# Finer one-hot groups, ping-pong PSUM for the layer-2 table phase, and reordered start-up work on ScalarE and VectorE

A Trainium2 kernel in raw Bass, reviewed for correctness before it was run.

## The reference

~~~python
import numpy as np
import jax
import jax.numpy as jnp
def _softmax(x, axis=-1):
    return jax.nn.softmax(x, axis=axis)
def _gelu(x):
    return jax.nn.gelu(x, approximate=True)
def _silu(x):
    return jax.nn.silu(x)
def _sigmoid(x):
    return jax.nn.sigmoid(x)
def _layernorm(x, axis=-1, eps=1e-05):
    m = jnp.mean(x, axis=axis, keepdims=True)
    v = jnp.var(x, axis=axis, keepdims=True)
    return (x - m) / jnp.sqrt(v + eps)
def _scatter_add(tgt, idx, src, axis=0):
    return tgt.at[idx].add(src)
def _segment_sum(src, seg, n):
    return jax.ops.segment_sum(src, seg, n)
kernel_name = 'mk_gnn_preln_d2_gnn_r32_f59db1'
def setup_inputs(seed: int=0):
    np.random.seed(seed)
    _w = jnp.asarray
    def _rec_inputs():
        import jax
        import jax.numpy as jnp
        _gk = jax.random.key(seed)
        x = -0.0001006 + 1 * jax.random.normal(jax.random.fold_in(_gk, 1), (3125, 48), jnp.float32)
        _s = jax.random.randint(jax.random.fold_in(_gk, 2), (50000,), 0, 3125, jnp.int32)
        _d = jax.random.randint(jax.random.fold_in(_gk, 3), (50000,), 0, 3125, jnp.int32)
        _loop = jnp.arange(3125, dtype=jnp.int32)
        src = jnp.concatenate([_s, _d, _loop])
        dst = jnp.concatenate([_d, _s, _loop])
        _o = jnp.argsort(dst, stable=True)
        src = src[_o]
        dst = dst[_o]
        edge_attr_48 = -4.21973e-05 + 0.999841 * jax.random.normal(jax.random.fold_in(_gk, 12), (103125, 48), jnp.float32)
        return (x, src, dst, edge_attr_48)
    x, src, dst, edge_attr_48 = _rec_inputs()
    def _L0_gnn_setup():
        import jax, jax.numpy as jnp
        import numpy as np
        N_NODES = 3125
        N_EDGES = 50000
        D_FEAT = 48
        key = jax.random.key(seed)
        k1, k2, k3, k4 = jax.random.split(key, 4)
        node_feat = jax.random.normal(k1, (N_NODES, D_FEAT), dtype=jnp.float32)
        edge_feat = jax.random.normal(k2, (N_EDGES, D_FEAT), dtype=jnp.float32)
        src = jax.random.randint(k3, (N_EDGES,), 0, N_NODES, dtype=jnp.int32)
        dst = jax.random.randint(k4, (N_EDGES,), 0, N_NODES, dtype=jnp.int32)
        eps = jnp.zeros((1,), dtype=jnp.float32)
        return {'node_feat': node_feat, 'edge_feat': edge_feat, 'src': src, 'dst': dst, 'eps': eps}
    _L0_gnn_all = _L0_gnn_setup()
    _L0_gnn_in = {k: v for k, v in _L0_gnn_all.items() if k in ('eps',)}
    del _L0_gnn_all
    def _L1_gnn_setup():
        import jax, jax.numpy as jnp
        import numpy as np
        N_NODES = 3125
        N_EDGES = 50000
        IN_FEAT = 48
        OUT_FEAT = 48
        key = jax.random.key(seed)
        k_h, k_src, k_dst, k_tw, k_tb, k_pw, k_pb = jax.random.split(key, 7)
        lim = 1.0 / np.sqrt(IN_FEAT)
        return {'h': jax.random.normal(k_h, (N_NODES, IN_FEAT), dtype=jnp.float32), 'theta_w': jax.random.uniform(k_tw, (OUT_FEAT, IN_FEAT), jnp.float32, -lim, lim), 'theta_b': jax.random.uniform(k_tb, (OUT_FEAT,), jnp.float32, -lim, lim), 'phi_w': jax.random.uniform(k_pw, (OUT_FEAT, IN_FEAT), jnp.float32, -lim, lim), 'phi_b': jax.random.uniform(k_pb, (OUT_FEAT,), jnp.float32, -lim, lim), 'src': jax.random.randint(k_src, (N_EDGES,), 0, N_NODES, dtype=jnp.int64), 'dst': jax.random.randint(k_dst, (N_EDGES,), 0, N_NODES, dtype=jnp.int64)}
    _L1_gnn_all = _L1_gnn_setup()
    _L1_gnn_in = {k: v for k, v in _L1_gnn_all.items() if k in ('theta_w', 'theta_b', 'phi_w', 'phi_b')}
    del _L1_gnn_all
    return {'x': x, 'src': src, 'dst': dst, 'edge_attr_48': edge_attr_48, 'L0_gnn_eps': _L0_gnn_in['eps'], 'L1_gnn_theta_w': _L1_gnn_in['theta_w'], 'L1_gnn_theta_b': _L1_gnn_in['theta_b'], 'L1_gnn_phi_w': _L1_gnn_in['phi_w'], 'L1_gnn_phi_b': _L1_gnn_in['phi_b']}
def reference(x, src, dst, edge_attr_48, L0_gnn_eps, L1_gnn_theta_w, L1_gnn_theta_b, L1_gnn_phi_w, L1_gnn_phi_b):
    import jax
    import jax.numpy as jnp
    def _L0_gnn_ref(node_feat, edge_feat, src, dst, eps):
        import jax, jax.numpy as jnp
        import numpy as np
        N_NODES = 3125
        N_EDGES = 50000
        D_FEAT = 48
        m = jax.nn.relu(node_feat[src] + edge_feat)
        neigh = jax.ops.segment_sum(m, dst, num_segments=N_NODES)
        return (1.0 + eps[0]) * node_feat + neigh
    def _L1_gnn_ref(h, theta_w, theta_b, phi_w, phi_b, src, dst):
        import jax, jax.numpy as jnp
        import numpy as np
        N_NODES = 3125
        N_EDGES = 50000
        IN_FEAT = 48
        OUT_FEAT = 48
        phi_all = h @ phi_w.T + phi_b
        diff = h[dst] - h[src]
        e = diff @ theta_w.T + theta_b + phi_all[src]
        out = jax.ops.segment_max(e, dst, num_segments=N_NODES)
        out = jnp.where(jnp.isneginf(out), 0.0, out)
        return out
    h = jnp.maximum(_layernorm(x, axis=-1), 0.0)
    x = x + _L0_gnn_ref(h, edge_attr_48, src, dst, L0_gnn_eps)
    h = jnp.maximum(_layernorm(x, axis=-1), 0.0)
    x = x + _L1_gnn_ref(h, L1_gnn_theta_w, L1_gnn_theta_b, L1_gnn_phi_w, L1_gnn_phi_b, src, dst)
    return x
_drawn_inputs = setup_inputs
def setup_inputs(seed=0):
    import zlib
    import numpy as np
    out = dict(_drawn_inputs(seed))
    spreads = {}
    factors = {'L1_gnn_theta_w': 3.64, 'L1_gnn_theta_b': 8.0, 'L1_gnn_phi_w': 4.336, 'L1_gnn_phi_b': 8.0}
    for name, (base, spread) in spreads.items():
        noise = np.random.default_rng([zlib.crc32(name.encode()), seed]).standard_normal(out[name].shape)
        drawn = base * np.exp(spread * noise) if base else spread * noise
        out[name] = jnp.asarray(drawn.astype(out[name].dtype))
    for name, factor in factors.items():
        out[name] = (out[name] * factor).astype(out[name].dtype)
    return out
~~~

## The kernel before

This version passed the check below.

Parts that the change does not touch are left out, as marked.

~~~python
from contextlib import ExitStack
import concourse.bass as bass
from concourse import mybir
P = 128
ALU = mybir.AluOpType
ACT = mybir.ActivationFunctionType
F32 = mybir.dt.float32
F16 = mybir.dt.float16
BF16 = mybir.dt.bfloat16
I32 = mybir.dt.int32
AX_X = mybir.AxisListType.X
BIG = 3.0e38
LN_EPS = 1e-5
def gnn_two_layer_kernel(nc, x, src, src_cols, dst, edge_attr, eps, theta_t, theta_b, phi_t, phi_b, out):
    N, D = x.shape
    E = src.shape[0]
    COLS = -(-E // P)
    LAST = E - (P - 1) * COLS
    T = 31
    CHUNKS = COLS // T
    PAIRS = CHUNKS // 2
    A = -(-N // P)
    NT = N - (A - 1) * P
    FULL = (LAST // T) // 2
    assert COLS == CHUNKS * T and CHUNKS == 2 * PAIRS and FULL == PAIRS - 1 and 0 < LAST < COLS
    PB = 8
    TBL = 4
    Q = ((12, 12), (12, 12))
    G = tuple(tuple(T - q for q in pair) for pair in Q)
    QMAX = max(q for pair in Q for q in pair)
    SPLITS = 3
    H = -(-A // 2)
    BANK = 4
    BANKS = 3
    def odd_rows(q):
        return q // (q & -q)
    assert all(odd_rows(q) > 1 for pair in Q for q in pair) and QMAX <= BANK * BANKS and H * P <= 2048
    FIRST = [(0, H - H % 2), (H - H % 2, A)]
    WHOLE = A // PB * PB
    NODES = [(a, a + PB) for a in range(0, WHOLE - PB, PB)]
    NODES += [(a, min(a + TBL, A)) for a in range(WHOLE - PB, A, TBL)]
    GROUPS = [(0, 5), (5, 9), (9, H)]
    NG = len(GROUPS)
    assert 2 * GROUPS[0][1] <= FIRST[0][1]
    CENTRE = N // 2
    assert N - CENTRE <= 2048
    HALF = COLS // 2
    A2 = 2 * H
    assert A <= CHUNKS <= A2
    table_d = [nc.dram_tensor(f"table{L}_d", (A * P, D), F32) for L in range(2)]
    key_d = nc.dram_tensor("key_d", (COLS * P,), F16)
    scan_d = [nc.dram_tensor(f"scan{L}_d", (P * COLS, D), F32) for L in range(2)]
    with ExitStack() as ctx:
        def sb(name, shape, dt=F32):
            return ctx.enter_context(nc.sbuf_tensor(name, shape, dt))
        def psum(name, shape):
            return ctx.enter_context(nc.psum_tensor(name, shape, F32))
        def sem(name):
            return ctx.enter_context(nc.semaphore(name))
        dst_i = sb("dst_i", [P, COLS], I32)
        src_i = sb("src_i", [P, COLS], I32)
        same = sb("same", [P, COLS])
        dst_c = sb("dst_c", [P, COLS], F16)
# ... lines 64 to 77 left out
        cen = sb("cen", [P, 2 * H, D])
        hid = sb("hid", [P, 2 * H, D])
        val = sb("val", [P, A, D])
        atab = sb("atab", [P, 2 * H, D])
        nstat = sb("nstat", [P, 4, A])
        hT = [sb(f"hT{g}", [65, PB * P]) for g in range(2)]
        wcat = sb("wcat", [65, 2 * D])
        eps_t = sb("eps_t", [P, 1])
        rowsel = sb("rowsel", [P, A2 * P], F16)
        fixsel = sb("fixsel", [P, A2 * P])
        iota_f = sb("iota_f", [P, P])
        pidx = sb("pidx", [P, 1])
        ident = sb("ident", [P, P])
        shift = sb("shift", [P, P])
        wrap = sb("wrap", [P, P])
# ... lines 93 to 99 left out
        cum = sb("cum", [P, A])
        scratch = sb("scratch", [P, A])
        has = sb("has", [P, A])
        end_i = sb("end_i", [P, A], I32)
        edge_i = sb("edge_i", [P, 4], I32)
        edge = sb("edge", [P, 4])
        flag = sb("flag", [P, 8])
        through = [sb(f"through{L}", [P, D]) for L in range(2)]
        throughT = [sb(f"throughT{L}", [D, P]) for L in range(2)]
        trail = sb("trail", [P, D])
        trailT = sb("trailT", [D, P])
        carryT = sb("carryT", [D, P + 1])
        carry = sb("carry", [P, D + 1])
        fixpen = sb("fixpen", [P, A])
        banks = psum("banks", [P, 8, 512])
        ps_gat = [banks[:, BANKS * s:BANKS * (s + 1), :] for s in range(2)]
        ps_row, ps_small = banks[:, 6, :], banks[:, 7, :]
        ps_fix, ps_hT, ps_tab = banks[:, 0:4, :], banks[:, 4:6, :], banks[:, 6:8, :]
        edges_in = sem("edges_in")
        x_in = [sem(f"x_in{g}") for g in range(2)]
        cols_in = sem("cols_in")
        key_out = sem("key_out")
        key_in = [[sem(f"key_in{L}{s}") for s in range(2)] for L in range(2)]
        small_in = sem("small_in")
        w_in = sem("w_in")
        attr_in = [sem(f"attr_in{s}") for s in range(2)]
        table_out = [sem(f"table_out{L}") for L in range(2)]
        gathered = [[sem(f"gathered{L}{s}") for s in range(2)] for L in range(2)]
        stored = [[sem(f"stored{L}{s}") for s in range(2)] for L in range(2)]
        ends_in = [[sem(f"ends_in{L}{g}") for g in range(len(NODES))] for L in range(2)]
        out_done = sem("out_done")
        pads_set = sem("pads_set")
        iota_done = sem("iota_done")
        numbers_done = sem("numbers_done")
        flags_ready = sem("flags_ready")
        keep_set = sem("keep_set")
        consts_ready = sem("consts_ready")
        var_ready = sem("var_ready")
        std_ready = sem("std_ready")
        table_ready = [sem(f"table_ready{L}") for L in range(2)]
        idx_ready = [sem(f"idx_ready{L}") for L in range(2)]
        summed = [sem(f"summed{L}") for L in range(2)]
# ... lines 142 to 166 left out
        hT_mm = sem("hT_mm")
        hT_copied = sem("hT_copied")
        tab_mm = sem("tab_mm")
        tab_copied = sem("tab_copied")
        out_ready = sem("out_ready")
        chunk_begun = sem("chunk_begun")
        dve_step = sem("dve_step")
        blocks_ready = sem("blocks_ready")
        masks_ready = sem("masks_ready")
        hT_set = sem("hT_set")
        block = ctx.enter_context(nc.Block())
        dst_rows = dst[0:(P - 1) * COLS].rearrange("(p t) -> p t", p=P - 1)
        attr_head = edge_attr[0:(P - 1) * COLS, :].rearrange("(p t) f -> p (t f)", p=P - 1)
        attr_full = bass.AP(edge_attr.tensor, 0, [[COLS * D, P], [1, LAST * D]])
        def full_cols(v):
            return bass.AP(v.tensor, 0, [[COLS, P], [1, LAST]])
        def scan_rows(L):
            return scan_d[L].ap().rearrange("(p t) f -> p (t f)", p=P)
# ... lines 185 to 190 left out
        def pair_view(tile, a, b):
            return tile[:, a:b + b % 2, :].rearrange("p (h z) f -> p h (z f)", z=2)
        block_i = msg[:].rearrange("p f t -> p (f t)").bitcast(I32)[:, 0:COLS]
        @block.sync
        def _(sp):
# ... lines 196 to 202 left out
            for tile, v in ((src_i, src), (dst_i, dst)):
                head = v[0:(P - 1) * COLS].rearrange("(p t) -> p t", p=P - 1)
                sp.dma_start(tile[:, 0:LAST], full_cols(v)).then_inc(edges_in, 16)
                sp.dma_start(tile[0:P - 1, LAST:COLS], head[:, LAST:COLS]).then_inc(edges_in, 16)
                if tile is src_i:
                    sp.wait_ge(keys_made, 1)
# ... lines 209 to 222 left out
            with nc.allow_non_contiguous_dma(reason="one dst of each row"):
# ... lines 224 to 228 left out
                sp.dma_start(edge_i[P - 2:P - 1, 3:4], last_first).then_inc(small_in, 16)
            sp.dma_start(wcat[0:D, 0:D], phi_t).then_inc(w_in, 16)
            sp.dma_start(wcat[0:D, D:2 * D], theta_t).then_inc(w_in, 16)
            sp.dma_start(wcat[64:65, 0:D], phi_b.rearrange("(a b) -> a b", a=1)).then_inc(w_in, 16)
            sp.dma_start(wcat[64:65, D:2 * D], theta_b.rearrange("(a b) -> a b", a=1)).then_inc(w_in, 16)
            def store_chunk(L, i, s):
                sp.wait_ge(unpacked[L], 2 * i + s + 1)
                sp.dma_start(scan_rows(L)[:, bass.ds((2 * i + s) * T * D, T * D)],
                             rows[s][:].rearrange("p t f -> p (t f)")).then_inc(stored[L][s], 16)
            def store_table(L, tile, a, b, n):
                sp.wait_ge(table_ready[L], n)
                sp.dma_start(table_d[L].ap().rearrange("(a b) f -> b a f", b=P)[:, a:b, :], tile[:, a:b, :]).then_inc(table_out[L], 16)
            def next_key(L, i, s):
# ... lines 242 to 273 left out
            for s in range(2):
                store_chunk(1, PAIRS - 1, s)
            for g, (a, b) in enumerate(NODES):
                sp.wait_ge(out_ready, g + 1)
                if a < A - 1:
                    e = min(b, A - 1)
                    sp.dma_start(node_rows(out)[:, a:e, :], val[:, a:e, :]).then_inc(out_done, 16)
                if b == A:
                    sp.dma_start(out[(A - 1) * P:N, :], val[0:NT, A - 1, :]).then_inc(out_done, 16)
            sp.wait_ge(out_done, 16 * (sum(a < A - 1 for a, _ in NODES) + 1))
        @block.gpsimd
        def _(pool):
            nc.gpsimd.iota(pidx[:], [[0, 1]], base=0, channel_multiplier=1, allow_small_or_imprecise_dtypes=True)
            nc.gpsimd.iota(iota_f[:], [[1, P]], base=0, channel_multiplier=0, allow_small_or_imprecise_dtypes=True)
            nc.gpsimd.iota(node[:], [[P, A2]], base=0, channel_multiplier=1, allow_small_or_imprecise_dtypes=True
                           ).then_inc(iota_done, 1)
            nc.gpsimd.iota(fixsel[:], [[1, A2 * P]], base=0, channel_multiplier=0, allow_small_or_imprecise_dtypes=True
                           ).then_inc(numbers_done, 1)
            for g in range(2):
                nc.gpsimd.memset(hT[g][:], 0.0).then_inc(hT_set, 1)
                pool.wait_ge(hT_set, 2 * g + 1)
                nc.gpsimd.memset(hT[g][64:65, :], 1.0).then_inc(hT_set, 1)
                pool.wait_ge(hT_set, 2 * g + 2)
            pool.wait_ge(blocks_ready, 1)
            nc.gpsimd.tensor_copy(mask[:, :, 1], block_i)
            nc.gpsimd.tensor_scalar(mask[:, :, 0], block_i, -1.0, 1.0, ALU.mult, ALU.add).then_inc(masks_ready, 1)
            def gather_chunk(L, i, s):
                pool.wait_ge(idx_ready[L], 2 * i + s + 1)
                pool.sem_inc(chunk_begun, 1)
                to = gat[s] if L == 0 else attr[s]
                for t in range(G[L][s]):
                    nc.gpsimd.indirect_dma_start(
# ... lines 306 to 308 left out
            for L in range(2):
                pool.wait_ge(table_out[L], 16 * len((FIRST, NODES)[L]))
                with pool.Fori(0, PAIRS) as i:
                    for s in range(2):
# ... lines 313 to 316 left out
                if L == 1:
                    pool.wait_ge(hid_ready, len(NODES))
                for g, (a0, a1) in enumerate(NODES):
                    for a in range(a0, a1):
                        nc.gpsimd.indirect_dma_start(
# ... lines 322 to 325 left out
        def _(act):
            def load_idx(L, i, s):
                nc.scalar.copy(idx[s][:, 0:G[L][s]], src_i[:, bass.ds((2 * i + s) * T, G[L][s])]).then_inc(idx_ready[L], 1)
            def rebase_key(L, i, s):
                act.wait_ge(key_in[L][s], 16 * (i + 1))
                nc.scalar.activation(key_view(L, s), keyraw[s][:, 0:Q[L][s] * P].rearrange("p (r c) -> p r c", r=odd_rows(Q[L][s])),
                                     ACT.Identity, bias=negj[:]).then_inc(key_ready[L], 1)
            def root(n, a, b):
                act.wait_ge(var_ready, n)
                nc.scalar.activation(nstat[:, 3, a:b], nstat[:, 2, a:b], ACT.Sqrt).then_inc(std_ready, 1)
            def cast_part(L, g, n, tile, a, b):
                if n:
                    act.wait_ge(rest_ready[L][n - 1], g + 1)
                nc.scalar.copy(parts[:, a // 2:-(-b // 2), n, :], pair_view(tile if n == 0 else atab, a, b)).then_inc(part_cast[L][n], 1)
            def count_row(k, half):
                act.wait_ge(row_mm, 2 * k + half + 1)
                if half == 0:
                    nc.scalar.copy(rowno[:, bass.ds(k, 1)], ps_row[:, HALF:HALF + 1])
                act.wait_ge(row_read, 2 * k + half + 1)
                nc.scalar.activation(signed[:], ps_row[:, 0:HALF], ACT.Sign, bias=node[:, bass.ds(k, 1)], scale=-1.0,
                                     accum_out=signs[:, half, bass.ds(k, 1)]).then_inc(row_read, 1)
            act.sem_inc(row_read, 1)
            act.wait_ge(edges_in, 64)
            for s in range(2):
                load_idx(0, 0, s)
            root(1, *FIRST[0])
            act.wait_ge(consts_ready, 1)
            rebase_key(0, 0, 0)
            root(2, *FIRST[1])
            for g, (a, b) in enumerate(FIRST):
                act.wait_ge(table_ready[0], g + 1)
                for n in range(SPLITS):
                    cast_part(0, g, n, hid, a, b)
            rebase_key(0, 0, 1)
            def rows_free(L, i):
                for s in range(2):
                    act.wait_ge(stored[L][s], 16 * (i + 1))
            def chunk(L, i, s, more):
                k = 2 * i + s
                nc.scalar.activation(keep[:, :, 1:T + 1], same[:, bass.ds(k * T, T)].unsqueeze(1).to_broadcast([P, D, T]), ACT.Copy,
                                     scale=(1.0, BIG)[L], bias=(0.0, -BIG)[L])
                if L == 0:
                    count_row(k, 0)
                act.wait_ge(summed[L], k + 1)
                if L == 1:
                    act.wait_ge(gathered[L][s], 16 * G[L][s] * (i + 1))
                if L == 0 and more:
                    load_idx(L, i + 1, s)
                nc.scalar.activation(msg[:, :, 1:T + 1].rearrange("p f t -> p t f"), attr[s][:],
                                     ACT.Relu if L == 0 else ACT.Copy).then_inc(msg_ready[L], 1)
                if L == 0:
                    count_row(k, 1)
                if more:
                    if L == 1:
                        act.wait_ge(msg_ready[L], k + 1)
                        load_idx(L, i + 1, s)
                    rebase_key(L, i + 1, s)
                act.wait_ge(scanned[L], k + 1)
                nc.scalar.copy(rows[s][:], state[s][:, :, 1:T + 1].rearrange("p f t -> p t f")).then_inc(unpacked[L], 1)
            def chunks(L):
                with act.Fori(0, PAIRS - 1) as i:
                    for s in range(2):
                        chunk(L, i, s, True)
                    rows_free(L, i)
                for s in range(2):
                    chunk(L, PAIRS - 1, s, False)
            act.wait_ge(flags_ready, 1)
            act.wait_ge(key_out, 16)
            chunks(0)
            for s in range(2):
                load_idx(1, 0, s)
                rebase_key(1, 0, s)
            root(3, *NODES[0])
            act.wait_ge(hT_set, 4)
            for g, (a, b) in enumerate(NODES):
                act.wait_ge(hT_mm, g + 1)
                nc.scalar.copy(hT[g % 2][0:D, 0:(b - a) * P].rearrange("f (k e) -> f k e", k=-(-(b - a) // TBL)),
                               ps_hT[0:D, 0:-(-(b - a) // TBL), 0:min(b - a, TBL) * P]).then_inc(hT_copied, 1)
                if g + 1 < len(NODES):
                    root(g + 4, *NODES[g + 1])
                act.wait_ge(tab_mm, g + 1)
                for z, tile in enumerate((cen, hid)):
                    n = min(b - a, TBL)
                    last_copy = nc.scalar.copy(
                        tile[:, a:b, :].rearrange("p (k a) f -> p k a f", a=n),
                        ps_tab[:, 0:(b - a) // n, 0:n * 2 * D].rearrange("p k (a c f) -> p k a c f", a=n, c=2)[:, :, :, z, :])
                last_copy.then_inc(table_ready[1], 1)
                act.wait_ge(table_ready[1], g + 1)
                cast_part(1, g, 0, cen, a, b)
            for n in range(1, SPLITS):
                for g, (a, b) in enumerate(NODES):
                    cast_part(1, g, n, cen, a, b)
            rows_free(0, PAIRS - 1)
            act.wait_ge(keep_set, 2)
            chunks(1)
        @block.vector
        def _(dve):
            steps = [0]
            def step(ins):
                steps[0] += 1
                ins.then_inc(dve_step, 1)
                dve.wait_ge(dve_step, steps[0])
            def over_features(v, n=A):
                return v.unsqueeze(2).to_broadcast([P, n, D])
            def layernorm_relu(n, a, b):
                x_, c, h = xin[:, a:b, :], cen[:, a:b, :], hid[:, a:b, :]
                total, mean, var, std = (nstat[:, j, a:b] for j in range(4))
                step(nc.vector.tensor_reduce(total, x_, AX_X, ALU.add))
# ... lines 434 to 441 left out
            def take_rest(L, g, n, tile, a, b):
                dve.wait_ge(part_cast[L][n], g + 1)
                v = pair_view(tile if n == 0 else atab, a, b)
                nc.vector.tensor_tensor(pair_view(atab, a, b), v, parts[:, a // 2:-(-b // 2), n, :], ALU.subtract).then_inc(rest_ready[L][n], 1)
            nc.vector.memset(src_i[:, LAST:COLS], 0)
            nc.vector.memset(dst_i[:, LAST:COLS], N)
            nc.vector.memset(wcat[:], 0.0)
            nc.vector.memset(edge_i[:], -1)
            nc.vector.memset(xin[:, A - 1, :], 0.0).then_inc(pads_set, 1)
            nc.vector.memset(hid[:, A:A2, :], 0.0)
            dve.wait_ge(iota_done, 1)
            nc.vector.tensor_scalar(negj[:], pidx[:], -1.0, None, ALU.mult)
            nc.vector.tensor_copy(pidx_h[:], pidx[:])
            nc.vector.tensor_scalar(node[:], node[:], 0.5 - CENTRE, None, ALU.add).then_inc(consts_ready, 1)
            dve.wait_ge(cols_in, 16)
            cols_i = rows[0][:].rearrange("p t f -> p (t f)").bitcast(I32)[:, 0:COLS]
            low_i, high_i = (v[:].rearrange("p f t -> p (f t)").bitcast(I32)[:, 0:COLS] for v in state)
            keys = rows[1][:].rearrange("p t f -> p (t f)").bitcast(F16)[:, 0:COLS]
            nc.vector.tensor_scalar(low_i, cols_i, P - 1, None, ALU.bitwise_and)
            step(nc.vector.tensor_scalar(high_i, cols_i, 8, 7, ALU.logical_shift_right, ALU.logical_shift_left))
            nc.vector.tensor_tensor(keys, high_i, low_i, ALU.add).then_inc(keys_made, 1)
            for g, (a, b) in enumerate(FIRST):
                dve.wait_ge(x_in[g], 16 * (g + 1))
                layernorm_relu(g + 1, a, b).then_inc(table_ready[0], 1)
            dve.wait_ge(edges_in, 64)
            nc.vector.tensor_scalar(block_i, src_i[:], P, 7, ALU.bitwise_and, ALU.logical_shift_right).then_inc(blocks_ready, 1)
            def onehot_of(L, s, h):
                return nc.vector.tensor_scalar(onehot[:, h, 0:Q[L][s] * P], key_view(L, s), float(h * P), None, ALU.is_equal)
            def onehots(L, k, s):
                dve.wait_ge(key_ready[L], k + 1)
                for j, (a, b) in enumerate(GROUPS):
                    dve.wait_ge(groups_done[L], NG * k + j + 1)
                    for h in range(a, b):
                        last_one = onehot_of(L, s, h)
                    last_one.then_inc(onehot_ready[L], 1)
            dve.sem_inc(psum_read[0], 2)
            dve.sem_inc(psum_read[1], 2)
            dve.wait_ge(key_ready[0], 1)
            for j, (a, b) in enumerate(GROUPS):
                for h in range(a, b):
                    last_one = onehot_of(0, 0, h)
                    if h % (SPLITS + 1) < SPLITS - 1 and h // (SPLITS + 1) < len(FIRST):
                        g = h // (SPLITS + 1)
                        take_rest(0, g, h % (SPLITS + 1), hid, *FIRST[g])
                last_one.then_inc(onehot_ready[0], 1)
            dve.wait_ge(small_in, 16 * 7)
            dve.wait_ge(numbers_done, 1)
# ... lines 489 to 498 left out
            def constants():
                nc.vector.memset(carryT[:, 0:1], 0.0)
                nc.vector.memset(carry[:, D:D + 1], 1.0)
                nc.vector.tensor_scalar(ident[:], iota_f[:], pidx[:], None, ALU.is_equal)
                nc.vector.tensor_scalar(shift[:], iota_f[:], -1.0, pidx[:], ALU.add, ALU.is_equal)
                step(nc.vector.tensor_scalar(wrap[:], iota_f[:], float(P - 1), pidx[:], ALU.add, ALU.is_equal))
                step(nc.vector.tensor_scalar(eps_t[:], eps_t[:], 1.0, None, ALU.add))
                step(nc.vector.scalar_tensor_tensor(xin[:], hid[:, 0:A, :], eps_t[:], xin[:], ALU.mult, ALU.add))
                dve.wait_ge(w_in, 64)
                nc.vector.tensor_tensor(wcat[0:D, 0:D], wcat[0:D, 0:D], wcat[0:D, D:2 * D], ALU.subtract)
            def cut_segments():
                step(nc.vector.tensor_tensor(flag[:, 0:1], edge[:, 0:1], edge[:, 1:2], ALU.is_equal))
# ... lines 511 to 521 left out
            def scan_chunk(L, i, s):
# ... lines 523 to 525 left out
                dve.wait_ge(carried[L], k + 1)
                ops = (ALU.mult, ALU.add) if L == 0 else (ALU.add, ALU.max)
                flat = [v[:].rearrange("p f t -> p (f t)") for v in (state[s], keep, msg)]
                nc.vector.tensor_tensor_scan(flat[0], flat[1], flat[2], 0.0, *ops).then_inc(scanned[L], 1)
                dve.wait_ge(scanned[L], k + 1)
            def pick(L, i, s):
                k = 2 * i + s
                dve.wait_ge(groups_done[L], NG * (k + 2))
                q = Q[L][s]
                m = mask[:, bass.ds(k * T + G[L][s], q), :].rearrange("p q z -> p (q z)")
                for a, b in ((0, q // BANK), (q // BANK, -(-q // BANK))):
                    if a < b:
                        n = min(q - a * BANK, (b - a) * BANK)
                        c = n // (b - a) * 2
                        ins = nc.vector.tensor_tensor(
# ... lines 541 to 546 left out
            def sum_chunk(L, i, s, attr_dmas):
                k = 2 * i + s
                own, q = attr[s][:, G[L][s]:T, :], Q[L][s]
                if L == 0:
# ... lines 551 to 557 left out
                    nc.vector.tensor_tensor(theirs, theirs, gat[s][:], ALU.add).then_inc(summed[L], 1)
                else:
                    pick(L, i, s)
                    nc.vector.tensor_tensor(own, picked[:, 0:q, 0, :], picked[:, 0:q, 1, :], ALU.add).then_inc(summed[L], 1)
            def layer(L):
                with dve.Fori(0, PAIRS - 1) as i:
                    for s in range(2):
                        onehots(L, 2 * i + s + 1, 1 - s)
                        sum_chunk(L, i, s, 1)
                        scan_chunk(L, i, s)
                i = PAIRS - 1
                for s in range(2):
                    if s == 0:
                        onehots(L, 2 * i + 1, 1)
                    if L == 0:
                        (constants, cut_segments)[s]()
                    sum_chunk(L, i, s, 2 if 0 < LAST - (2 * FULL + s) * T < T else 1)
                    scan_chunk(L, i, s)
            layer(0)
            dve.wait_ge(row_read, 2 * CHUNKS + 1)
            step(nc.vector.tensor_tensor(cum[:], signs[:, 0, 0:A], signs[:, 1, 0:A], ALU.add))
            step(nc.vector.tensor_scalar(cum[:], cum[:], 0.5, COLS / 2.0, ALU.mult, ALU.add))
            step(nc.vector.tensor_scalar(scratch[:], rowno[:, 0:A], float(COLS), None, ALU.mult))
            nc.vector.tensor_tensor(cum[:], cum[:], scratch[:], ALU.add).then_inc(cum_ready, 1)
            dve.wait_ge(cum_ready, 1)
            step(nc.vector.tensor_scalar(scratch[:], cum[:], -1.0, 0.0, ALU.add, ALU.max))
            nc.vector.tensor_copy(end_i[:], scratch[:]).then_inc(end_ready, 1)
            dve.wait_ge(cum_mm, 1)
            step(nc.vector.tensor_tensor(has[:], cum[:], ps_row[:, 0:A], ALU.subtract))
            step(nc.vector.tensor_scalar(has[:], has[:], 0.0, 1.0, ALU.max, ALU.min))
            def stitch(L):
                nc.vector.tensor_copy(trail[:], state[1][:, :, T]).then_inc(trail_ready, 1)
                dve.wait_ge(trail_mm, L + 1)
                nc.vector.tensor_copy(trailT[:], ps_small[0:D, 0:P])
                step(nc.vector.tensor_copy(throughT[L][:], ps_small[0:D, P:2 * P]))
                ops = (ALU.mult, ALU.add) if L == 0 else (ALU.add, ALU.max)
                nc.vector.tensor_tensor_scan(carryT[:, 1:P + 1], throughT[L][:], trailT[:], 0.0, *ops).then_inc(carryT_ready, 1)
                dve.wait_ge(carry_mm, L + 1)
                nc.vector.tensor_copy(carry[:, 0:D], ps_small[:, 0:D]).then_inc(carry_ready, 1)
            def fix(a, b):
                n = b - a
                o = a % PB * (D + 1)
                return ps_fix[:, a // PB, o:o + n * (D + 1)].rearrange("p (a f) -> p a f", a=n)
            stitch(0)
            nc.vector.memset(cen[:, A:A2, :], 0.0)
            onehots(1, 0, 0)
            dve.wait_ge(fix_mm, 1)
            for a in range(0, A, PB):
                b = min(a + PB, A)
                step(nc.vector.tensor_tensor(xin[:, a:b, :], xin[:, a:b, :], fix(a, b)[:, :, 0:D], ALU.add))
            for g, (a, b) in enumerate(NODES):
                dve.wait_ge(ends_in[0][g], 16 * (b - a))
                v = val[:, a:b, :]
                step(nc.vector.tensor_tensor(v, v, over_features(has[:, a:b], b - a), ALU.mult))
                step(nc.vector.tensor_tensor(xin[:, a:b, :], xin[:, a:b, :], v, ALU.add))
                layernorm_relu(g + 3, a, b).then_inc(hid_ready, 1)
            for n in range(SPLITS - 1):
                for g, (a, b) in enumerate(NODES):
                    take_rest(1, g, n, cen, a, b)
            nc.vector.memset(keep[:, :, 0], -BIG)
            nc.vector.memset(state[1][:, :, T], 0.0).then_inc(keep_set, 2)
            layer(1)
            stitch(1)
            dve.wait_ge(fix_mm, 2)
            for g, (a, b) in enumerate(NODES):
                n = b - a
                c, f, ps = cen[:, a:b, :], fixpen[:, a:b], fix(a, b)
                step(nc.vector.tensor_scalar(f, ps[:, :, D], BIG, -BIG, ALU.mult, ALU.add))
                step(nc.vector.tensor_tensor(c, ps[:, :, 0:D], f.unsqueeze(2).to_broadcast([P, n, D]), ALU.add))
            for g, (a, b) in enumerate(NODES):
                v, c = val[:, a:b, :], cen[:, a:b, :]
                dve.wait_ge(ends_in[1][g], 16 * (b - a))
                step(nc.vector.tensor_tensor(v, v, c, ALU.max))
                step(nc.vector.tensor_tensor(v, v, hid[:, a:b, :], ALU.add))
                step(nc.vector.tensor_tensor(v, v, over_features(has[:, a:b], b - a), ALU.mult))
                nc.vector.tensor_tensor(v, v, xin[:, a:b, :], ALU.add).then_inc(out_ready, 1)
        @block.tensor
        def _(pe):
            def find_row(k, half):
                pe.wait_ge(rowsel_ready, 1)
                pe.wait_ge(row_read, 2 * k + half + 1)
                sel, cols = rowsel[:, bass.ds(k * P, P)], slice(half * HALF, (half + 1) * HALF)
                if half == 0:
                    nc.tensor.matmul(ps_row[:, HALF:HALF + 1], sel, pidx_h[:], start=True, stop=True)
                nc.tensor.matmul(ps_row[:, 0:HALF], sel, dst_c[:, cols], start=True, stop=True).then_inc(row_mm, 1)
            for L in range(2):
                pe.sem_inc(groups_done[L], NG)
            def gather_chunk(L, i, s):
                k = 2 * i + s
                for j, (a, b) in enumerate(GROUPS):
                    pe.wait_ge(onehot_ready[L], NG * k + j + 1)
                    if j == 0:
                        pe.wait_ge(psum_read[L], k + 1)
                    if L == 0 and j == 1:
                        pe.wait_ge(part_cast[0][SPLITS - 1], len(FIRST))
                    for h in range(a, b):
                        w = D * min(A - 2 * h, 2)
                        for q in range(Q[L][s]):
                            for n in range(SPLITS):
                                o = q % BANK * 2 * D
                                last_one = nc.tensor.matmul(
                                    ps_gat[s][:, q // BANK, o:o + w], onehot[:, h, q * P:(q + 1) * P], parts[:, h, n, 0:w],
                                    start=(h == 0 and q % BANK == 0 and n == 0),
                                    stop=(h == H - 1 and n == SPLITS - 1 and (q % BANK == BANK - 1 or q == Q[L][s] - 1)))
                    last_one.then_inc(groups_done[L], 1)
                    if L == 0 and j:
                        find_row(k, j - 1)
            def layer(L):
                for n in range(SPLITS):
                    pe.wait_ge(part_cast[L][n], (1, len(NODES))[L])
                with pe.Fori(0, PAIRS) as i:
                    for s in range(2):
                        gather_chunk(L, i, s)
            def stitch(L):
                pe.wait_ge(trail_ready, L + 1)
                nc.tensor.transpose(ps_small[0:D, 0:P], trail[:], ident[:])
                nc.tensor.transpose(ps_small[0:D, P:2 * P], through[L][:], ident[:]).then_inc(trail_mm, 1)
                pe.wait_ge(carryT_ready, L + 1)
                nc.tensor.transpose(ps_small[:, 0:D], carryT[:, 0:P], ident[0:D, 0:D]).then_inc(carry_mm, 1)
                pe.wait_ge(carry_ready, L + 1)
                for a in range(A):
                    o = (a % PB) * (D + 1)
                    last_one = nc.tensor.matmul(ps_fix[:, a // PB, o:o + D + 1], fixsel[:, a * P:(a + 1) * P], carry[:],
                                                start=True, stop=True)
                last_one.then_inc(fix_mm, 1)
            layer(0)
            pe.wait_ge(cum_ready, 1)
            nc.tensor.matmul(ps_row[:, 0:A], shift[:], cum[:], start=True, stop=False)
            nc.tensor.matmul(ps_row[:, 1:A], wrap[:], cum[:, 0:A - 1], start=False, stop=True).then_inc(cum_mm, 1)
            stitch(0)
            for g, (a, b) in enumerate(NODES):
                pe.wait_ge(hid_ready, g + 1)
                if g:
                    pe.wait_ge(hT_copied, g)
                for n in range(b - a):
                    last_one = nc.tensor.transpose(ps_hT[0:D, n // TBL, n % TBL * P:(n % TBL + 1) * P], hid[:, a + n, :], ident[:])
                last_one.then_inc(hT_mm, 1)
                pe.wait_ge(hT_copied, g + 1)
                if g:
                    pe.wait_ge(table_ready[1], g)
                for n in range(b - a):
                    o = n % TBL * 2 * D
                    last_one = nc.tensor.matmul(ps_tab[:, n // TBL, o:o + 2 * D], hT[g % 2][:, n * P:(n + 1) * P], wcat[:],
                                                start=True, stop=True)
                last_one.then_inc(tab_mm, 1)
            layer(1)
            stitch(1)
def kernel(x, src, dst, edge_attr_48, L0_gnn_eps, L1_gnn_theta_w, L1_gnn_theta_b, L1_gnn_phi_w, L1_gnn_phi_b):
    import numpy as _np
    import concourse.bacc as _bacc
    from concourse import mybir as _mybir
    from concourse.bass_utils import run_bass_kernel_spmd as _run
    src = _np.asarray(src)
    runs = _np.zeros((P, -(-src.shape[0] // P)), src.dtype)
    runs.reshape(-1)[: src.shape[0]] = src
    ins = {
        "x": x, "src": src, "src_cols": runs.T, "dst": dst, "edge_attr": edge_attr_48, "eps": L0_gnn_eps,
        "theta_t": _np.asarray(L1_gnn_theta_w).T, "theta_b": L1_gnn_theta_b,
        "phi_t": _np.asarray(L1_gnn_phi_w).T, "phi_b": L1_gnn_phi_b,
    }
    nc = _bacc.Bacc("TRN2", target_bir_lowering=False, num_devices=1)
    arrays, args = {}, []
    for name, a in ins.items():
        a = _np.ascontiguousarray(a)
        arrays[f"in_{name}_dram"] = a
        args.append(nc.dram_tensor(f"in_{name}_dram", a.shape, _mybir.dt.from_np(a.dtype), kind="ExternalInput").ap())
    out = nc.dram_tensor("out_dram", tuple(_np.shape(x)), F32, kind="ExternalOutput").ap()
# ... lines 725 to 728 left out
~~~

## The change

The change lets TensorE start each gather chunk earlier by cutting the one-hot masks into four groups instead of three. It double-buffers the transposed-activation and table banks in PSUM, so that transposes, weight products and ScalarE copies of consecutive node groups overlap. ScalarE loads its Sqrt table early and does the first root and key rebase before waiting for the edges. VectorE builds the block parity between the two layernorms and postpones the last one-hot group of layer 2.

~~~diff
--- before.py
+++ after.py
@@ -38,11 +38,12 @@
     FIRST = [(0, H - H % 2), (H - H % 2, A)]
     WHOLE = A // PB * PB
     NODES = [(a, a + PB) for a in range(0, WHOLE - PB, PB)]
     NODES += [(a, min(a + TBL, A)) for a in range(WHOLE - PB, A, TBL)]
-    GROUPS = [(0, 5), (5, 9), (9, H)]
+    GROUPS = [(0, 2), (2, 5), (5, 9), (9, H)]
     NG = len(GROUPS)
-    assert 2 * GROUPS[0][1] <= FIRST[0][1]
+    WITH_SECOND = min(j for j, (_, h) in enumerate(GROUPS) if 2 * h > FIRST[0][1])
+    assert NG > 2
     CENTRE = N // 2
     assert N - CENTRE <= 2048
     HALF = COLS // 2
     A2 = 2 * H
@@ -113,9 +114,11 @@
         fixpen = sb("fixpen", [P, A])
         banks = psum("banks", [P, 8, 512])
         ps_gat = [banks[:, BANKS * s:BANKS * (s + 1), :] for s in range(2)]
         ps_row, ps_small = banks[:, 6, :], banks[:, 7, :]
-        ps_fix, ps_hT, ps_tab = banks[:, 0:4, :], banks[:, 4:6, :], banks[:, 6:8, :]
+        ps_fix = banks[:, 0:4, :]
+        ps_hT = [banks[:, 4:6, :], banks[:, 0:2, :]]
+        ps_tab = [banks[:, 6:8, :], banks[:, 2:4, :]]
         edges_in = sem("edges_in")
         x_in = [sem(f"x_in{g}") for g in range(2)]
         cols_in = sem("cols_in")
         key_out = sem("key_out")
@@ -344,14 +347,16 @@
                 act.wait_ge(row_read, 2 * k + half + 1)
                 nc.scalar.activation(signed[:], ps_row[:, 0:HALF], ACT.Sign, bias=node[:, bass.ds(k, 1)], scale=-1.0,
                                      accum_out=signs[:, half, bass.ds(k, 1)]).then_inc(row_read, 1)
             act.sem_inc(row_read, 1)
+            act.wait_ge(iota_done, 1)
+            nc.scalar.activation(scratch[:, 0:1], pidx[:], ACT.Sqrt)
+            root(1, *FIRST[0])
+            act.wait_ge(consts_ready, 1)
+            rebase_key(0, 0, 0)
             act.wait_ge(edges_in, 64)
             for s in range(2):
                 load_idx(0, 0, s)
-            root(1, *FIRST[0])
-            act.wait_ge(consts_ready, 1)
-            rebase_key(0, 0, 0)
             root(2, *FIRST[1])
             for g, (a, b) in enumerate(FIRST):
                 act.wait_ge(table_ready[0], g + 1)
                 for n in range(SPLITS):
@@ -394,25 +399,37 @@
             chunks(0)
             for s in range(2):
                 load_idx(1, 0, s)
                 rebase_key(1, 0, s)
-            root(3, *NODES[0])
-            act.wait_ge(hT_set, 4)
-            for g, (a, b) in enumerate(NODES):
+            def copy_transposed(g):
                 act.wait_ge(hT_mm, g + 1)
-                nc.scalar.copy(hT[g % 2][0:D, 0:(b - a) * P].rearrange("f (k e) -> f k e", k=-(-(b - a) // TBL)),
-                               ps_hT[0:D, 0:-(-(b - a) // TBL), 0:min(b - a, TBL) * P]).then_inc(hT_copied, 1)
-                if g + 1 < len(NODES):
-                    root(g + 4, *NODES[g + 1])
+                if g > 1:
+                    act.wait_ge(tab_mm, g - 1)
+                a, b = NODES[g]
+                n = -(-(b - a) // TBL)
+                nc.scalar.copy(hT[g % 2][0:D, 0:(b - a) * P].rearrange("f (k e) -> f k e", k=n),
+                               ps_hT[g % 2][0:D, 0:n, 0:min(b - a, TBL) * P]).then_inc(hT_copied, 1)
+            def copy_tables(g):
                 act.wait_ge(tab_mm, g + 1)
+                a, b = NODES[g]
+                n = min(b - a, TBL)
                 for z, tile in enumerate((cen, hid)):
-                    n = min(b - a, TBL)
                     last_copy = nc.scalar.copy(
                         tile[:, a:b, :].rearrange("p (k a) f -> p k a f", a=n),
-                        ps_tab[:, 0:(b - a) // n, 0:n * 2 * D].rearrange("p k (a c f) -> p k a c f", a=n, c=2)[:, :, :, z, :])
+                        ps_tab[g % 2][:, 0:(b - a) // n, 0:n * 2 * D].rearrange("p k (a c f) -> p k a c f", a=n, c=2)[:, :, :, z, :])
                 last_copy.then_inc(table_ready[1], 1)
                 act.wait_ge(table_ready[1], g + 1)
                 cast_part(1, g, 0, cen, a, b)
+            act.wait_ge(hT_set, 4)
+            root(len(FIRST) + 1, *NODES[0])
+            for g in range(len(NODES)):
+                if g == 1:
+                    root(len(FIRST) + 3, *NODES[2])
+                copy_transposed(g)
+                ahead = 1 if g == 0 else g + 2
+                if ahead < len(NODES):
+                    root(len(FIRST) + ahead + 1, *NODES[ahead])
+                copy_tables(g)
             for n in range(1, SPLITS):
                 for g, (a, b) in enumerate(NODES):
                     cast_part(1, g, n, cen, a, b)
             rows_free(0, PAIRS - 1)
@@ -462,15 +479,16 @@
             nc.vector.tensor_tensor(keys, high_i, low_i, ALU.add).then_inc(keys_made, 1)
             for g, (a, b) in enumerate(FIRST):
                 dve.wait_ge(x_in[g], 16 * (g + 1))
                 layernorm_relu(g + 1, a, b).then_inc(table_ready[0], 1)
-            dve.wait_ge(edges_in, 64)
-            nc.vector.tensor_scalar(block_i, src_i[:], P, 7, ALU.bitwise_and, ALU.logical_shift_right).then_inc(blocks_ready, 1)
+                if g == 0:
+                    dve.wait_ge(edges_in, 64)
+                    nc.vector.tensor_scalar(block_i, src_i[:], P, 7, ALU.bitwise_and, ALU.logical_shift_right).then_inc(blocks_ready, 1)
             def onehot_of(L, s, h):
                 return nc.vector.tensor_scalar(onehot[:, h, 0:Q[L][s] * P], key_view(L, s), float(h * P), None, ALU.is_equal)
-            def onehots(L, k, s):
+            def onehots(L, k, s, first=0, end=NG):
                 dve.wait_ge(key_ready[L], k + 1)
-                for j, (a, b) in enumerate(GROUPS):
+                for j, (a, b) in enumerate(GROUPS[first:end], first):
                     dve.wait_ge(groups_done[L], NG * k + j + 1)
                     for h in range(a, b):
                         last_one = onehot_of(L, s, h)
                     last_one.then_inc(onehot_ready[L], 1)
@@ -599,9 +617,9 @@
                 o = a % PB * (D + 1)
                 return ps_fix[:, a // PB, o:o + n * (D + 1)].rearrange("p (a f) -> p a f", a=n)
             stitch(0)
             nc.vector.memset(cen[:, A:A2, :], 0.0)
-            onehots(1, 0, 0)
+            onehots(1, 0, 0, end=NG - 1)
             dve.wait_ge(fix_mm, 1)
             for a in range(0, A, PB):
                 b = min(a + PB, A)
                 step(nc.vector.tensor_tensor(xin[:, a:b, :], xin[:, a:b, :], fix(a, b)[:, :, 0:D], ALU.add))
@@ -613,8 +631,9 @@
                 layernorm_relu(g + 3, a, b).then_inc(hid_ready, 1)
             for n in range(SPLITS - 1):
                 for g, (a, b) in enumerate(NODES):
                     take_rest(1, g, n, cen, a, b)
+            onehots(1, 0, 0, first=NG - 1)
             nc.vector.memset(keep[:, :, 0], -BIG)
             nc.vector.memset(state[1][:, :, T], 0.0).then_inc(keep_set, 2)
             layer(1)
             stitch(1)
@@ -647,9 +666,9 @@
                 for j, (a, b) in enumerate(GROUPS):
                     pe.wait_ge(onehot_ready[L], NG * k + j + 1)
                     if j == 0:
                         pe.wait_ge(psum_read[L], k + 1)
-                    if L == 0 and j == 1:
+                    if L == 0 and j == WITH_SECOND:
                         pe.wait_ge(part_cast[0][SPLITS - 1], len(FIRST))
                     for h in range(a, b):
                         w = D * min(A - 2 * h, 2)
                         for q in range(Q[L][s]):
@@ -659,10 +678,10 @@
                                     ps_gat[s][:, q // BANK, o:o + w], onehot[:, h, q * P:(q + 1) * P], parts[:, h, n, 0:w],
                                     start=(h == 0 and q % BANK == 0 and n == 0),
                                     stop=(h == H - 1 and n == SPLITS - 1 and (q % BANK == BANK - 1 or q == Q[L][s] - 1)))
                     last_one.then_inc(groups_done[L], 1)
-                    if L == 0 and j:
-                        find_row(k, j - 1)
+                    if L == 0 and j >= NG - 2:
+                        find_row(k, j - (NG - 2))
             def layer(L):
                 for n in range(SPLITS):
                     pe.wait_ge(part_cast[L][n], (1, len(NODES))[L])
                 with pe.Fori(0, PAIRS) as i:
@@ -684,23 +703,33 @@
             pe.wait_ge(cum_ready, 1)
             nc.tensor.matmul(ps_row[:, 0:A], shift[:], cum[:], start=True, stop=False)
             nc.tensor.matmul(ps_row[:, 1:A], wrap[:], cum[:, 0:A - 1], start=False, stop=True).then_inc(cum_mm, 1)
             stitch(0)
-            for g, (a, b) in enumerate(NODES):
+            def transpose_hid(g):
+                a, b = NODES[g]
                 pe.wait_ge(hid_ready, g + 1)
-                if g:
-                    pe.wait_ge(hT_copied, g)
+                if g > 1:
+                    pe.wait_ge(hT_copied, g - 1)
                 for n in range(b - a):
-                    last_one = nc.tensor.transpose(ps_hT[0:D, n // TBL, n % TBL * P:(n % TBL + 1) * P], hid[:, a + n, :], ident[:])
+                    last_one = nc.tensor.transpose(ps_hT[g % 2][0:D, n // TBL, n % TBL * P:(n % TBL + 1) * P], hid[:, a + n, :], ident[:])
                 last_one.then_inc(hT_mm, 1)
+            def multiply_weights(g):
+                a, b = NODES[g]
                 pe.wait_ge(hT_copied, g + 1)
-                if g:
-                    pe.wait_ge(table_ready[1], g)
+                if g > 1:
+                    pe.wait_ge(table_ready[1], g - 1)
                 for n in range(b - a):
                     o = n % TBL * 2 * D
-                    last_one = nc.tensor.matmul(ps_tab[:, n // TBL, o:o + 2 * D], hT[g % 2][:, n * P:(n + 1) * P], wcat[:],
+                    last_one = nc.tensor.matmul(ps_tab[g % 2][:, n // TBL, o:o + 2 * D], hT[g % 2][:, n * P:(n + 1) * P], wcat[:],
                                                 start=True, stop=True)
                 last_one.then_inc(tab_mm, 1)
+            transpose_hid(0)
+            multiply_weights(0)
+            transpose_hid(1)
+            for g in range(1, len(NODES)):
+                if g + 1 < len(NODES):
+                    transpose_hid(g + 1)
+                multiply_weights(g)
             layer(1)
             stitch(1)
 def kernel(x, src, dst, edge_attr_48, L0_gnn_eps, L1_gnn_theta_w, L1_gnn_theta_b, L1_gnn_phi_w, L1_gnn_phi_b):
     import numpy as _np
~~~

## The check

The check is the build for the chip, then a run in the instruction-level simulator with its race detector on. The run must end, and the outputs must be finite and agree with the reference within bounds. The ways it can end:

A. it passes
B. a data race: two accesses to the same memory (SBUF, PSUM or DRAM) that nothing orders, a PSUM bank conflict among them
C. a semaphore race: a wait that different increments can meet, or an increment or clear that is not ordered with a wait and can change what the wait sees
D. deadlock or hang: instructions wait on each other for ever, whether the build finds the cycle, the simulator stops, or the run times out
E. NaN or inf turns up in an output or on the way
F. wrong values: finite, but they differ from the reference by more than the check allows
G. a read of memory that was never written or still holds another tile's data, or an access out of bounds
H. the build refuses the kernel: no space, an operand or instruction that the hardware rules do not allow, or a check of the builder such as low-precision accumulation
I. the chip stops the program with an error

## The review, before the run

Sizes: COLS = 806, CHUNKS = 26, A = 25, H = 13, FIRST = [(0,12),(12,25)]. NODES = [(0,8),(8,16),(16,20),(20,24),(24,25)].

**PSUM reuse, the riskiest part.** `ps_hT` is now banks 4:6 and 0:2, and `ps_tab` is banks 6:8 and 2:4. The four regions are disjoint, but banks 0:4 are also `ps_fix`.
- VectorE reads `fix(a, b)` in stepped adds before any layer-2 `hid_ready`. `transpose_hid(1)`, the first write to bank 0, waits for `hid_ready` 2. `multiply_weights(1)` is later still.
- `ps_row` and `ps_small` are read by VectorE before `hid_ready` 1, as in the old code.
- Layer 1 gathers write banks 0:6. PE first waits for `part_cast[1][0]` at 5. Each of those casts follows `act.wait_ge(table_ready[1], g + 1)`, so every `ps_tab` read has finished. Every `ps_hT` read is covered by `hT_copied`.
- The first gather matmul in each bank has `start`, so old written-bits do not matter.

**Ping-pong counts.**
- `transpose_hid(g)` needs copy g-2, and `hT_copied >= g - 1` says that.
- `multiply_weights(g)` needs `copy_tables(g-2)`, and `table_ready[1] >= g - 1` says that.
- `copy_transposed(g)` overwrites `hT[g % 2]` after `tab_mm >= g - 1`, which means product g-2 is done.
- `copy_tables(g)` overwrites `hid[:, a:b]` after `hT_mm >= g + 1`, so the transposes have read it.

**Deadlock in the table phase.** Write T for transpose, M for product, C for copy of the transpose and B for copy of the tables.
- PE runs T0 M0 T1 T2 M1 T3 M2 T4 M3 M4.
- ScalarE runs root3 C0 root4 B0 root5 C1 root6 B1 C2 root7 B2 C3 B3 C4 B4. The roots come in order 3 to 7, which matches `layernorm_relu(g + 3, ...)`.
- T2 needs layernorm 2, hence root5, which needs only B0 and so M0.
- B1 needs M1, behind T2, which root5 has already released.
- B2 needs M2 behind T3, hence root6, which is earlier. B3 needs M3 behind T4, hence root7, which is earlier.
- No cycle exists.

**Groups.** `WITH_SECOND` = 2, because 2·5 = 10 is within 12 and 2·9 = 18 is not. Groups 0 and 1 touch blocks 0 to 9 only, which the first cast covers. Every shown count scales with `NG`: the initial credit, `NG * k + j + 1`, and `NG * (k + 2)` in `pick`. `find_row` still follows groups (5,9) and (9,13).

The initial one-hot loop issues `take_rest` at h = 0, 1, 4 and 5 in the same order. Attaching `last_one.then_inc` after a later instruction already happened at h = 4 in the old version.

**Split of `onehots(1, 0, 0)`.** Groups 0 to 2 wait for counts 1 to 3, and the last waits for 4. All are met by PE's credit of 4. The total is four increments of `onehot_ready[1]`. Key buffer 0 is not rewritten before `summed[1]` reaches 1, and that comes later on VectorE.

**Start-up order.** `rebase_key(0, 0, 0)` now precedes the `edges_in` wait and `load_idx`. The hidden loader could matter if the first key load depended on `idx_ready` or `chunk_begun`. The old code rebased this key before `root(2)`, and the pool cannot begin a chunk before both table parts are stored. A dependence on `chunk_begun` would therefore have hung before. Likewise `edges_in` cannot depend on a layernorm, since ScalarE used to wait for it before `root(1)`. The earlier VectorE wait is therefore safe.

`block_i` lies in `msg`, which the second layernorm's visible operands do not touch.

**The warm-up Sqrt.** It reads `pidx` after `iota_done`, with values 0 to 127, and writes `scratch[:, 0:1]`. The later VectorE write of `scratch` is ordered by in-order ScalarE completion and `std_ready`. The code already relies on this for `rowno`, whose copy has no increment of its own.

Shapes hold for the one-block group: n = 1 and one bank. Column 25 of `cen` is zeroed before use. The arithmetic is unchanged.

The place least worthy of trust is the start-up reordering against SP lines that are not shown.

Chances: A 90, B 3, C 1, D 3, E 0.5, F 1, G 0.5, H 0.5, I 0.5.

Forecast: A.

## The result

The version passed the check.

## Which parts matter

Each of these was run through the same check:

- the change without its part at lines 663 to 703 (from `if L == 0 and j:`) of the kernel before: was refused by the build ("IndexError: slice (Some(806), Some(1209), None) for dimension 1 is out of range [0, 806] for [128, 806] /   line 702, in _: layer(0) /   line 689, in layer: gather_chunk(L, i, s)")

## Why

The check passed, and the visible lines order the shared regions treated below, except where lines left out are named. Where nothing was run separately, this is marked.

**Row search.** E = 103125 gives COLS = 806, CHUNKS = 26 and HALF = 403. With NG = 4, `if L == 0 and j >= NG - 2` and `find_row(k, j - (NG - 2))` run at j = 2 and 3, so the halves are 0 and 1. The old lines would also reach half 2, whose slice is 806 to 1209.

The run without the PE part shows this: the build refused it with "slice (Some(806), Some(1209), None) for dimension 1 is out of range [0, 806]". That part also held PE's table phase. The build stopped in `layer(0)`, so the run says nothing about the table phase.

**PSUM aliasing.** The second `ps_hT` pair is banks 0:2 and the second `ps_tab` pair is banks 2:4, which together are `ps_fix`. VectorE finishes the stepped `fix(a, b)` adds before the loop that increments `hid_ready`. `transpose_hid(1)` waits for `hid_ready` 2, and `multiply_weights(1)` comes later on PE. Layer 1's gathers wait for five increments of `part_cast[1][0]`. The fifth comes at the end of `copy_tables(4)`, after its copies, so all copies out of banks 0:6 are over.

**Ping-pong.** PE issues T0 M0 T1 T2 M1 T3 M2 T4 M3 M4, for transposes and products. T2 can be written before the copy of T1 has run, so `ps_hT[g % 2]` is needed. With one pair, a wait of `hT_copied >= g - 1` would let T2 overwrite T1's output (not run).

The new waits themselves are also implied by program order together with the other waits. T(g) follows M(g-2), which waited for `hT_copied` g-1. `copy_transposed(g)` follows `copy_tables(g-1)`, which waited for `tab_mm` g. M(g) needs `copy_transposed(g)`, which follows the `table_ready[1]` wait of trip g-1. Dropping one such wait alone should not break the order (not run).

**Progress.** M(g) stands behind T(g+1) on PE for g = 1 to 3, and T(g+1) needs that group's layernorm and its root. So the root of group g+1 must come before `copy_tables(g)` on ScalarE. ScalarE takes roots 3 to 7 in order: root 5 before `copy_transposed(1)`, root 6 before `copy_tables(1)`, root 7 before `copy_tables(2)`. Putting root 5 after `copy_tables(1)` would close a cycle: that copy waits for M1, M1 stands behind T2, and T2 waits for layernorm 5 (not run; VectorE's wait for the root is in lines left out).

**Finer groups.** `WITH_SECOND` is 2, since 4 and 10 are within 12 and 18 is not. Groups 0 and 1 read only node blocks 0 to 9, covered by the first cast. A value of 3 would let group (5, 9) read the third split of `parts` for blocks 12 to 17 with nothing ordering its cast; the first two splits are ordered through the `take_rest` waits ahead of that group's `onehot_ready` (not run). The split `onehots` call still yields four increments. Its waits for counts 1 to 4 are met by PE's initial `pe.sem_inc(groups_done[L], NG)`.

**Start-up.** The loads of `dst` stand behind SP's wait for `keys_made`, which VectorE increments before either layernorm. Some SP lines between them are left out, but in the old version, which passed, ScalarE waited for `edges_in` before `root(1)`, so the edge loads cannot need a layernorm that waits for its root. VectorE's earlier `edges_in` wait therefore closes no cycle. The warm-up write to `scratch` precedes, in ScalarE order, all 52 increments from `count_row`. The VectorE writes of `scratch` that are printed come after `dve.wait_ge(row_read, 2 * CHUNKS + 1)`, that is 53.

The key-load lines on SP are left out. That the earlier `rebase_key(0, 0, 0)` is safe rests on the pass and on indirect argument. Whether any reordering saves time is not shown.

## On a chip

The Trainium skill's PSUM page says that two engines on one bank and 32-partition quadrant at the same time raise an error and can corrupt data, so on a chip the overlap of PE and ScalarE rests on the bank split and the waits quoted above. Whether the early Sqrt moves a table load off the critical path, and whether the finer groups help, rests on nothing shown.

## The review in hindsight

The review forecast A and was right. The deciding steps were the list of who owns banks 0:4 at each moment and the interleaving of PE and ScalarE, with root 5, 6 and 7 each placed before the table copy that needs it. Its remark that `find_row` still follows groups (5,9) and (9,13) concerns the index shift that the partial run bears on: with the old lines the build refuses the kernel.

One argument was weaker than it had to be. It ordered the warm-up write to `scratch` by "in-order ScalarE completion and `std_ready`", though VectorE's wait for `std_ready` is not in the printed lines. The visible `dve.wait_ge(row_read, 2 * CHUNKS + 1)` settles the same point. It also presented the new ping-pong waits as the guards without noticing that program order and the other waits already imply them. Neither affects the verdict.

## What to carry to other kernels

When a list that drives a loop gains an entry, recompute every index derived from its position: the partial run shows the old `j - 1` running past the last column once there were four groups. When PSUM banks are given a second role, the Trainium skill's PSUM page makes bank and quadrant the unit to guard, so name each engine's last access in the old role and the wait that puts it before the first access in the new one. When work is software-pipelined across in-order engines, write out each engine's sequence and check that whatever stands ahead of a product in its queue is released before the consumer that waits for that product.
